# A change to a kernel

A Trainium2 kernel in Tile for eight cores. Each change is traced through the code before it is run; then its result is given, and at the end why.

## The inputs

From the reference program:

~~~python
kernel_name = 'mk_recurrent_d1_jaxref_r2_ae2d22'
~~~

The reference program's inputs, by name, type and shape, before any split over the cores:

~~~text
L0_attn_x: bfloat16 [4, 1024, 1024]
L0_attn_wq: bfloat16 [1024, 1024]
L0_attn_wk: bfloat16 [256, 1024]
L0_attn_wv: bfloat16 [256, 1024]
L0_attn_wo: bfloat16 [1024, 1024]
L0_ffn_in_gamma: bfloat16 [1024]
L0_ffn_in_beta: bfloat16 [1024]
L0_ffn_agg_w: bfloat16 [1024, 1024]
L0_ffn_agg_b: bfloat16 [1024]
L0_ffn_pn_gamma: bfloat16 [1024]
L0_ffn_pn_beta: bfloat16 [1024]
L0_ffn_d1_w: bfloat16 [1024, 4096]
L0_ffn_d1_b: bfloat16 [4096]
L0_ffn_d2_w: bfloat16 [4096, 1024]
L0_ffn_d2_b: bfloat16 [1024]
L0_ffn_bc_w: bfloat16 [1024, 1024]
L0_ffn_bc_b: bfloat16 [1024]
L0_ffn_gate_w: bfloat16 [1024, 1024]
L0_ffn_gate_b: bfloat16 [1024]
L0_ffn_out_gamma: bfloat16 [1024]
L0_ffn_out_beta: bfloat16 [1024]
~~~

## The kernel

This version passes the check below.

~~~python
import ml_dtypes
import numpy as np
import concourse.bass as bass
from concourse import mybir
from concourse import dve_ops
from concourse.libnrt import ArmIdentity
from concourse.kernels.custom_comms.operand import get_peer_info
from concourse.masks import make_identity
BF = mybir.dt.bfloat16
F32 = mybir.dt.float32
OP = mybir.AluOpType
AF = mybir.ActivationFunctionType
AX = mybir.AxisListType
ENG = mybir.EngineType
GROUPS = [list(range(8))]
ISQ = float(1.0 / np.sqrt(32.0))
ARM_PA = {a.logical: a.pa for a in (ArmIdentity(k, n=128) for k in range(128))}
ALL8 = ("core_a", "core_b", "hbm")
def input_shard_spec():
    return {
        "L0_attn_x": (("core_a", "core_b"), None, None),
        "L0_attn_wq": ("hbm", None),
        "L0_attn_wk": ("hbm", None),
        "L0_attn_wv": ("hbm", None),
        "L0_attn_wo": ("hbm", None),
        "L0_ffn_agg_w": (None, "hbm"),
        "L0_ffn_agg_b": ("hbm",),
        "L0_ffn_d1_w": (None, ALL8),
        "L0_ffn_d1_b": (ALL8,),
        "L0_ffn_d2_w": (ALL8, None),
        "L0_ffn_bc_w": (None, "hbm"),
        "L0_ffn_bc_b": ("hbm",),
        "L0_ffn_gate_w": (None, "hbm"),
        "L0_ffn_gate_b": ("hbm",),
        "L0_ffn_out_gamma": ("hbm",),
        "L0_ffn_out_beta": ("hbm",),
    }
def _tables():
    hd = 32
    theta = 1.0 / 10000.0 ** (np.arange(0, hd, 2, dtype=np.float32) / hd)
    fr = np.arange(1024, dtype=np.float32)[:, None] * theta[None, :]
    cos, sin = np.cos(fr), np.sin(fr)
    cT = np.repeat(cos.T, 2, axis=0)
    sT = np.repeat(sin.T, 2, axis=0)
    cT = np.tile(cT, (4, 1)).astype(np.float32)
    sT = np.tile(sT, (4, 1)).astype(np.float32)
    R = np.zeros((128, 128), np.float32)
    for i in range(64):
        R[2 * i + 1, 2 * i] = -1.0
        R[2 * i, 2 * i + 1] = 1.0
    W = np.zeros((128, 2, 2, 128), np.float32)
    for s in range(2):
        for q in range(128):
            k = s * 64 + q % 64 + 1
            W[q, s, 0, :] = np.where(np.arange(128) < k, -32768.0, 0.0)
            W[q, s, 1, :] = np.where(np.arange(128) >= k, 1.0, 0.0)
    W = W.reshape(128, 512)
    oh = np.zeros((8, 128, 4), np.float32)
    for r in range(8):
        oh[r, :, r // 2] = 1.0
    return cT, sT, R, W, oh
def kernel(tc, ins, outs):
    nc = tc.nc
    out = outs[0]
    V, A, G, PE, SP = nc.vector, nc.scalar, nc.gpsimd, nc.tensor, nc.sync
    cT, sT, R, W, oh = _tables()
    t_cos = nc.inline_tensor(cT, name="t_cos")
    t_sin = nc.inline_tensor(sT, name="t_sin")
    t_R = nc.inline_tensor(R.astype(ml_dtypes.bfloat16), name="t_R")
    t_W = nc.inline_tensor(W.astype(ml_dtypes.bfloat16), name="t_W")
    pad = np.zeros((2, 32, 1024), ml_dtypes.bfloat16)
    pad[0, 0, :] = 1.0
    t_pad = nc.inline_tensor(pad, name="t_pad")
    t_oh = nc.inline_tensor(oh, name="t_oh")
    recv = [nc.dram_tensor(f"recv_out{c}", [4, 256, 1024], BF) for c in range(4)]
    x = ins["L0_attn_x"][0]
    with (
        tc.sbuf_pool(name="const", bufs=1) as cp,
        tc.sbuf_pool(name="work", bufs=2) as wp,
        tc.psum_pool(name="psb", bufs=3) as pb,
        tc.psum_pool(name="psa", bufs=1) as pa,
        tc.psum_pool(name="psf", bufs=1) as pf,
        tc.manual_schedule(),
    ):
        TORD = [7, 6, 5, 4, 3, 2, 1, 0]
        xr = cp.tile([128, 8, 1024], BF, name="xr", tag="big")
        wkraw = cp.tile([128, 1024], BF, name="wkraw")
        A.dma_start(out=wkraw[:], in_=ins["L0_attn_wk"][:, :])
        for t in TORD:
            SP.dma_start(out=xr[:, t, :], in_=x[t * 128:(t + 1) * 128, :])
        wqraw = cp.tile([128, 4, 1024], BF, name="wqraw", tag="braw")
        for m in range(4):
            SP.dma_start(out=wqraw[:, m, :], in_=ins["L0_attn_wq"][m * 128:(m + 1) * 128, :])
        wvraw = cp.tile([128, 1024], BF, name="wvraw")
        A.dma_start(out=wvraw[:], in_=ins["L0_attn_wv"][:, :])
        Rb = cp.tile([128, 128], BF, name="Rb")
        A.dma_start(out=Rb[:], in_=t_R[:, :])
        pid = nc.sync.partition_id()
        hoff = (pid % 2) * 512
        ooff = 512 - (pid % 2) * 512
        ones_row = cp.tile([1, 128], BF, name="ones_row")
        V.memset(ones_row[:], 1.0)
        mhalf = cp.tile([128, 8], F32, name="mhalf")
        V.memset(mhalf[:], -0.5)
        ident = cp.tile([128, 128], BF, name="ident")
        make_identity(nc, ident[:])
        ones_f = cp.tile([128, 128], F32, name="ones_f")
        V.memset(ones_f[:], 1.0 / 1024.0)
        def colvec(nm, n):
            tl = cp.tile([128, n], BF, name="cv_" + nm)
            SP.dma_start(out=tl[:], in_=ins["L0_ffn_" + nm].rearrange("(k p) -> p k", p=128))
            return tl
        def load_w(nm, k):
            a = ins["L0_ffn_" + nm]
            tl = cp.tile([128, k, a.shape[1]], BF, name="w_" + nm, tag="w_" + nm.replace("bc", "agg"))
            SP.dma_start(out=tl[:], in_=a.rearrange("(k p) n -> p k n", p=128))
            return tl
        ing, inb = colvec("in_gamma", 8), colvec("in_beta", 8)
        aggw = load_w("agg_w", 8)
        aggb = colvec("agg_b", 4)
        cosT = cp.tile([128, 1024], F32, name="cosT")
        SP.dma_start(out=cosT[:], in_=t_cos[:, :])
        sinT = cp.tile([128, 1024], F32, name="sinT")
        SP.dma_start(out=sinT[:], in_=t_sin[:, :])
        ohs = cp.tile([128, 4], F32, name="ohs")
        SP.dma_start(out=ohs[:], in_=t_oh[bass.ds(pid, 1), :, :].rearrange("o p b -> p (o b)"))
        png, pnb = colvec("pn_gamma", 8), colvec("pn_beta", 8)
        d1b, d2b = colvec("d1_b", 4), colvec("d2_b", 8)
        d1w = load_w("d1_w", 8)
        kaug = cp.tile([128, 4, 1024], BF, name="kaug")
        qaug = cp.tile([128, 8, 1024], BF, name="qaug")
        for r in range(2):
            SP.dma_start(out=kaug[64 * r + 32:64 * r + 64, :, :],
                         in_=t_pad[0, :, :].rearrange("p (x q) -> p x q", x=1).to_broadcast([32, 4, 1024]))
            SP.dma_start(out=qaug[64 * r + 32:64 * r + 64, :, :],
                         in_=t_pad[1, :, :].rearrange("p (x q) -> p x q", x=1).to_broadcast([32, 8, 1024]))
        Wb = cp.tile([128, 512], BF, name="Wb")
        SP.dma_start(out=Wb[:], in_=t_W[:, :])
        UL = Wb[:].rearrange("p (s w i) -> p s w i", s=2, w=2)
        d2w = load_w("d2_w", 4)
        late = {}
        gw = late["gw"] = load_w("gate_w", 8)
        rows = late["rows"] = cp.tile([1, 2, 512], BF, name="rows")
        SP.dma_start(out=rows[:, 0, :], in_=ins["L0_ffn_gate_b"].rearrange("(o n) -> o n", o=1))
        SP.dma_start(out=rows[:, 1, :], in_=ins["L0_ffn_bc_b"].rearrange("(o n) -> o n", o=1))
        def tpose(blocks, pool=None, tag="b"):
            pt = (pool or pb).tile([128, len(blocks) * 128], BF, name="pt", tag=tag)
            for i, b in enumerate(blocks):
                PE.transpose(pt[:, i * 128:(i + 1) * 128], b, ident[:])
            return pt
        wkT = cp.tile([128, 8, 128], BF, name="wkT")
        wvT = cp.tile([128, 8, 128], BF, name="wvT")
        wqT = cp.tile([128, 8, 512], BF, name="wqT", tag="bT")
        xnT = cp.tile([128, 8, 1024], BF, name="xnT")
        mv = cp.tile([128, 8, 2], F32, name="mv")
        rstd = cp.tile([128, 8], F32, name="rstd")
        def wq_tp(m):
            pt = tpose([wqraw[:, m, k * 128:(k + 1) * 128] for k in range(8)])
            A.copy(out=wqT[:, :, m * 128:(m + 1) * 128], in_=pt[:].rearrange("p (k o) -> p k o", k=8))
        wsrc = cp.tile([128, 512], BF, name="wsrc")
        G.memset(wsrc[:], 0.0)
        def warm(n):
            ps = pf.tile([128, 512], F32, name="warm", tag="f")
            for i in range(n):
                PE.matmul(ps[:], lhsT=wsrc[:, 0:128], rhs=wsrc[:], start=True, stop=True)
        def stats(t):
            st = wp.tile([128, 2, 6], F32, name="st", bufs=3)
            for i in range(2):
                V.bn_stats(out=st[:, i, :], in_=xr[:, t, i * 512:(i + 1) * 512])
            V.bn_aggr(out=mv[:, t, :], in_=st[:])
            ve = wp.tile([128, 1], F32, name="ve", bufs=3)
            V.tensor_scalar(out=ve[:], in0=mv[:, t, 1:2], scalar1=1e-5, scalar2=None, op0=OP.add)
            G.tensor_tensor(out=rstd[:, t:t + 1], in0=ve[:], in1=mhalf[:, 0:1], op=OP.pow)
        def norm(t):
            xn = wp.tile([128, 1024], BF, name="xn")
            V.tensor_scalar(out=xn[:], in0=xr[:, t, :], scalar1=mv[:, t, 0:1], scalar2=rstd[:, t:t + 1],
                            op0=OP.subtract, op1=OP.mult)
            pt = tpose([xn[:, k * 128:(k + 1) * 128] for k in range(8)])
            A.copy(out=xnT[:, :, t * 128:(t + 1) * 128], in_=pt[:].rearrange("p (k q) -> p k q", k=8))
        def rsqrt(dst, src, n, eps):
            ve2 = wp.tile([128, n], F32, name="ve2")
            V.tensor_scalar(out=ve2[:], in0=src, scalar1=eps, scalar2=None, op0=OP.add)
            G.tensor_tensor(out=dst, in0=ve2[:], in1=mhalf[:, 0:n], op=OP.pow)
        def ln_cols(src2, nb, gam, bet, dst):
            V.tensor_tensor(out=src2[:, 1], in0=src2[:, 0], in1=src2[:, 0], op=OP.mult)
            yield
            ps = lnreg[:, 0:16 * nb]
            PE.matmul(ps, lhsT=ones_f[:], rhs=src2[:].rearrange("p s k b -> p (s k b)"), start=False, stop=True,
                      skip_group_check=True)
            yield
            mm = wp.tile([128, 2, nb], F32, name="mm")
            V.tensor_reduce(out=mm[:], in_=ps.rearrange("p (s k b) -> p s b k", s=2, k=8), axis=AX.X, op=OP.add)
            V.memset(ps, 0.0)
            va = wp.tile([128, nb], F32, name="va")
            V.tensor_tensor(out=va[:], in0=mm[:, 0, :], in1=mm[:, 0, :], op=OP.mult)
            V.tensor_tensor(out=va[:], in0=mm[:, 1, :], in1=va[:], op=OP.subtract)
            rs = wp.tile([128, nb], F32, name="rs")
            rsqrt(rs[:], va[:], nb, 1e-6)
            tt = wp.tile([128, 8, nb], F32, name="lntt")
            V.tensor_tensor(out=tt[:], in0=src2[:, 0], in1=mm[:, 0:1, :].to_broadcast([128, 8, nb]), op=OP.subtract)
            yield
            V.tensor_tensor(out=tt[:], in0=tt[:], in1=rs[:].rearrange("p (o b) -> p o b", o=1).to_broadcast([128, 8, nb]), op=OP.mult)
            V.tensor_tensor(out=tt[:], in0=tt[:], in1=gam[:].rearrange("p (k o) -> p k o", o=1).to_broadcast([128, 8, nb]), op=OP.mult)
            V.tensor_tensor(out=dst, in0=tt[:], in1=bet[:].rearrange("p (k o) -> p k o", o=1).to_broadcast([128, 8, nb]), op=OP.add)
            yield
        def gather_all(dst, src, expected=5000):
            with tc.collective(replica_groups=GROUPS, shared_outs=[dst], sems=1) as cc:
                inc = cc.remote_dma_broadcast_einops(dst, src, remote_sem=cc.sems[0], repeat="R p f -> S p R f")
                cc.wait_inc(cc.sems[0], inc, acquire=[dst], expected_ns=expected)
        fq = []
        cur = [None]
        def fstep():
            if cur[0] is None:
                if not fq:
                    return False
                cur[0] = fq.pop(0)
            if next(cur[0], "end") == "end":
                cur[0] = None
            return True
        def fdrain():
            while fstep():
                pass
        def urgent(g):
            fq.insert(0, g)
        accb = pa.tile([128, 512], F32, name="accb", tag="acc")
        V.memset(accb[:, 396:512], 0.0)
        lnreg, dreg, ereg = accb[:, 396:460], accb[:, 460:476], accb[:, 476:508]
        def ffn():
            xl = cp.tile([128, 2, 8, 1], F32, name="xl")
            V.tensor_copy(out=xl[:, 0], in_=xnT[:, :, 1023:1024])
            xln = cp.tile([128, 8, 1], BF, name="xln")
            yield from ln_cols(xl, 1, ing, inb, xln[:])
            ps = dreg[:, 0:4]
            for m in range(4):
                for k in range(8):
                    PE.matmul(ps[:, m:m + 1], lhsT=aggw[:, k, m * 128:(m + 1) * 128], rhs=xln[:, k, :],
                              start=False, stop=(k == 7), skip_group_check=True)
            yield
            th0 = cp.tile([128, 4], F32, name="th0")
            V.tensor_tensor(out=th0[:], in0=ps, in1=aggb[:], op=OP.add)
            V.memset(ps, 0.0)
            thall = cp.tile([128, 8, 4], F32, name="thall")
            gather_all(thall[:], th0[:])
            for _ in range(GAP):
                yield
            T2 = cp.tile([128, 2, 8, 4], F32, name="T2")
            thv = thall[:].rearrange("p (b h) m -> p h m b", h=2)
            for h in range(2):
                V.tensor_copy(out=T2[:, 0, 4 * h:4 * h + 4, :], in_=thv[:, h])
            for step in range(4):
                tb = wp.tile([128, 8, 4], BF, name="tb")
                yield from ln_cols(T2, 4, png, pnb, tb[:])
                ps = dreg.rearrange("p (a b) -> p a b", b=4)
                for m in range(4):
                    for k in range(8):
                        PE.matmul(ps[:, m, :], lhsT=d1w[:, k, m * 128:(m + 1) * 128], rhs=tb[:, k, :],
                                  start=False, stop=(k == 7), skip_group_check=True)
                yield
                hb = wp.tile([128, 4, 4], F32, name="hb")
                V.tensor_tensor(out=hb[:], in0=ps, in1=d1b[:].rearrange("p (k o) -> p k o", o=1).to_broadcast([128, 4, 4]), op=OP.add)
                V.memset(ps, 0.0)
                hg = wp.tile([128, 4, 4], BF, name="hg")
                A.activation(out=hg[:], in_=hb[:], func=AF.Gelu)
                yield
                yield
                ps = ereg.rearrange("p (a b) -> p a b", b=4)
                for mo in range(8):
                    for k in range(4):
                        PE.matmul(ps[:, mo, :], lhsT=d2w[:, k, mo * 128:(mo + 1) * 128], rhs=hg[:, k, :],
                                  start=False, stop=(k == 3), skip_group_check=True)
                yield
                part = cp.tile([128, 32], F32, name=f"part{step}")
                V.tensor_copy(out=part[:], in_=ps.rearrange("p k b -> p (k b)"))
                V.memset(ps, 0.0)
                allp = cp.tile([128, 8, 32], F32, name=f"allp{step}")
                gather_all(allp[:], part[:])
                for _ in range(GAP):
                    yield
                red = wp.tile([128, 8, 4], F32, name="red")
                V.tensor_reduce(out=red[:].rearrange("p k b -> p (k b)"), in_=allp[:].rearrange("p r f -> p f r"), axis=AX.X, op=OP.add)
                V.tensor_tensor(out=red[:], in0=red[:], in1=d2b[:].rearrange("p (k o) -> p k o", o=1).to_broadcast([128, 8, 4]), op=OP.add)
                V.tensor_tensor(out=T2[:, 0], in0=T2[:, 0], in1=red[:], op=OP.add)
            sel = wp.tile([128, 8, 4], F32, name="sel")
            V.tensor_tensor(out=sel[:], in0=T2[:, 0], in1=ohs[:].rearrange("p (o b) -> p o b", o=1).to_broadcast([128, 8, 4]), op=OP.mult)
            tsel = wp.tile([128, 8], F32, name="tsel")
            V.tensor_reduce(out=tsel[:], in_=sel[:], axis=AX.X, op=OP.add)
            trep = wp.tile([128, 8, 128], BF, name="trep", tag="xn")
            V.tensor_copy(out=trep[:], in_=tsel[:].rearrange("p (k o) -> p k o", o=1).to_broadcast([128, 8, 128]))
            yield
            bch = cp.tile([128, 512], BF, name="bch")
            def bc_gen():
                ps = pf.tile([128, 512], F32, name="bcps", tag="f")
                for k in range(8):
                    PE.matmul(ps[:], lhsT=trep[:, k, :], rhs=late["bcw"][:, k, :], start=(k == 0), stop=False)
                    if k % 3 == 2:
                        yield
                PE.matmul(ps[:], lhsT=ones_row[:], rhs=late["rows"][:, 1, :], start=False, stop=True)
                A.mul(out=bch[:], in_=ps[:], mul=0.5)
                late["bch"] = True
            og, ob, xh = late["og"], late["ob"], late["xh"]
            G.tensor_scalar(out=og[:], in0=og[:], scalar1=0.5, scalar2=None, op0=OP.mult)
            G.tensor_scalar(out=ob[:], in0=ob[:], scalar1=0.5, scalar2=None, op0=OP.mult)
            urgent(bc_gen())
            while "bch" not in late or late.get("gated", 0) < 8:
                yield
            yield
            oo = late["oo"]
            st2 = cp.tile([128, 8, 2], F32, name="st2")
            nmr = cp.tile([128, 8], F32, name="nmr")
            V.scalar_tensor_tensor(out=nmr[:], in0=mv[:, :, 0], scalar=-1.0, in1=rstd[:], op0=OP.mult, op1=OP.mult)
            def bn(t):
                st = wp.tile([128, 6], F32, name="st6")
                V.bn_stats(out=st[:], in_=oo[:, t, :])
                V.bn_aggr(out=st2[:, t, :], in_=st[:])
            prev = None
            for t in TORD2:
                xnh = wp.tile([128, 512], BF, name="xnh")
                A.activation(out=xnh[:], in_=xh[:, t, :], func=AF.Identity, scale=rstd[:, t:t + 1], bias=nmr[:, t:t + 1])
                o1 = wp.tile([128, 512], BF, name="o1")
                V.scalar_tensor_tensor(out=o1[:], in0=oo[:, t, :], scalar=1.0, in1=bch[:], op0=OP.add, op1=OP.mult)
                G.tensor_tensor(out=oo[:, t, :], in0=o1[:], in1=xnh[:], op=OP.add)
                yield
                if prev is not None:
                    bn(prev)
                prev = t
                yield
            bn(prev)
            stall = cp.tile([128, 8, 16], F32, name="stall")
            gather_all(stall[:], st2[:].rearrange("p t s -> p (t s)"))
            for _ in range(GAP):
                yield
            stsel = cp.tile([128, 16, 8], F32, name="stsel")
            V.tensor_tensor(out=stsel[:].rearrange("p f (b h) -> p f b h", h=2), in0=stall[:].rearrange("p (b h) f -> p f b h", h=2),
                            in1=ohs[:].rearrange("p (x b y) -> p x b y", x=1, y=1).to_broadcast([128, 16, 4, 2]), op=OP.mult)
            stsum = cp.tile([128, 16], F32, name="stsum")
            V.tensor_reduce(out=stsum[:], in_=stsel[:], axis=AX.X, op=OP.add)
            ssv = stsum[:].rearrange("p (t s) -> p t s", s=2)
            gm = cp.tile([128, 8], F32, name="gm")
            gd = cp.tile([128, 8], F32, name="gd")
            gv = cp.tile([128, 8], F32, name="gv")
            V.tensor_scalar(out=gm[:], in0=ssv[:, :, 0], scalar1=0.5, scalar2=None, op0=OP.mult)
            V.tensor_tensor(out=gd[:], in0=st2[:, :, 0], in1=gm[:], op=OP.subtract)
            V.tensor_tensor(out=gd[:], in0=gd[:], in1=gd[:], op=OP.mult)
            V.scalar_tensor_tensor(out=gv[:], in0=ssv[:, :, 1], scalar=0.5, in1=gd[:], op0=OP.mult, op1=OP.add)
            grs = cp.tile([128, 8], F32, name="grs")
            rsqrt(grs[:], gv[:], 8, 1e-6)
            yield
            yield
            ngm = cp.tile([128, 8], F32, name="ngm")
            V.scalar_tensor_tensor(out=ngm[:], in0=gm[:], scalar=-1.0, in1=grs[:], op0=OP.mult, op1=OP.mult)
            us = []
            for t in TORD2:
                u = wp.tile([128, 512], BF, name="u", bufs=4)
                A.activation(out=u[:], in_=oo[:, t, :], func=AF.Identity, scale=grs[:, t:t + 1], bias=ngm[:, t:t + 1])
                G.tensor_tensor(out=u[:], in0=u[:], in1=og[:], op=OP.mult)
                G.tensor_tensor(out=u[:], in0=u[:], in1=ob[:], op=OP.add)
                us.append((t, u))
                yield
                if len(us) == 3:
                    silu(oo, *us.pop(0))
                yield
            while us:
                yield
                silu(oo, *us.pop(0))
            late["gate"] = True
        def silu(oo, t, u):
            th = wp.tile([128, 512], BF, name="th")
            A.activation(out=th[:], in_=u[:], func=AF.Tanh)
            V.scalar_tensor_tensor(out=oo[:, t, :], in0=th[:], scalar=1.0, in1=u[:], op0=OP.add, op1=OP.mult)
        def late_loads():
            late["bcw"] = load_w("bc_w", 8)
        def late_loads2():
            xh = late["xh"] = cp.tile([128, 8, 512], BF, name="xh")
            SP.dma_start(out=xh[:], in_=x.rearrange("(t p) f -> p t f", p=128)[:, :, bass.ds(hoff, 512)])
            og = late["og"] = cp.tile([128, 512], BF, name="og")
            ob = late["ob"] = cp.tile([128, 512], BF, name="ob")
            SP.dma_start(out=og[:], in_=ins["L0_ffn_out_gamma"].rearrange("(o n) -> o n", o=1).to_broadcast([128, 512]))
            SP.dma_start(out=ob[:], in_=ins["L0_ffn_out_beta"].rearrange("(o n) -> o n", o=1).to_broadcast([128, 512]))
        def late_loads3():
            woraw = late["woraw"] = cp.tile([128, 4, 2, 512], BF, name="woraw", tag="braw")
            wov = ins["L0_attn_wo"].rearrange("(m p) f -> p m f", p=128)
            SP.dma_start(out=woraw[:, :, 0, :], in_=wov[:, :, bass.ds(hoff, 512)])
            SP.dma_start(out=woraw[:, :, 1, :], in_=wov[:, :, bass.ds(ooff, 512)])
        def proj(wT_of_k, c, dst, pool, tag, pool2, tag2):
            cs = slice(c * 512, (c + 1) * 512)
            ps = pool.tile([128, 512], F32, name="pj", tag=tag)
            for k in range(8):
                PE.matmul(ps[:], lhsT=wT_of_k(k), rhs=xnT[:, k, cs], start=(k == 0), stop=(k == 7))
                if k == 3:
                    yield
            raw = wp.tile([128, 512], BF, name="qraw")
            A.copy(out=raw[:], in_=ps[:])
            t1 = wp.tile([128, 512], F32, name="t1")
            G.tensor_tensor(out=t1[:], in0=raw[:], in1=cosT[:, cs], op=OP.mult)
            yield
            ps2 = pool2.tile([128, 512], F32, name="pj2", tag=tag2)
            PE.matmul(ps2[:], lhsT=Rb[:], rhs=raw[:], start=True, stop=True)
            t2 = wp.tile([128, 512], F32, name="t2")
            V.tensor_tensor(out=t2[:], in0=ps2[:], in1=sinT[:, cs], op=OP.mult)
            qn = wp.tile([128, 512], BF, name="qn")
            G.tensor_tensor(out=qn[:], in0=t1[:], in1=t2[:], op=OP.add)
            dst(qn, cs)
        def k_store(qn, cs):
            for m in range(4):
                for s in range(2):
                    SP.dma_start(out=kaug[64 * s:64 * s + 32, m, cs], in_=qn[32 * m:32 * m + 32, :])
        def kproj(c):
            return proj(lambda k: wkT[:, k, :], c, k_store, pf, "f", pb, "b")
        def qproj(m, c, pool2, tag2):
            def q_store(qn, cs):
                for r in range(4):
                    SP.dma_start(out=qaug[64 * (r % 2):64 * (r % 2) + 32, 2 * m + r // 2, cs], in_=qn[32 * r:32 * r + 32, :])
                late["q", m, c] = True
            return proj(lambda k: wqT[:, k, m * 128:(m + 1) * 128], c, q_store, pf, "f", pool2, tag2)
        V1 = cp.tile([128, 8, 4, 33], BF, name="V1")
        G.memset(V1[:, :, :, 32:33], 1.0)
        def vproj(hf):
            ps = pb.tile([128, 512], F32, name="pv", tag="b")
            for i in range(4):
                t = hf * 4 + i
                for k in range(8):
                    PE.matmul(ps[:, i * 128:(i + 1) * 128], lhsT=xnT[:, k, t * 128:(t + 1) * 128],
                              rhs=wvT[:, k, :], start=(k == 0), stop=(k == 7))
            A.copy(out=V1[:, hf * 4:hf * 4 + 4, :, 0:32],
                   in_=ps[:].rearrange("p (t m d) -> p t m d", t=4, m=4))
        def w_tp(raw_, dst):
            pt = tpose([raw_[:, k * 128:(k + 1) * 128] for k in range(8)])
            A.copy(out=dst[:].rearrange("p k o -> p (k o)"), in_=pt[:])
        GAP = 4
        TORD2 = [6, 7, 4, 5, 2, 3, 0, 1]
        ffn_gen = ffn()
        k1, q0, k0, q1 = kproj(1), qproj(0, 1, pb, "b"), kproj(0), qproj(1, 1, pb, "b")
        adv = lambda g: (lambda: next(g, None))
        side = {
            2: [lambda: wq_tp(0)],
            3: [lambda: w_tp(wvraw, wvT)],
            5: [adv(k1), adv(k1)],
            7: [adv(q0), adv(q0)],
            8: [adv(k1)],
            9: [lambda: vproj(1), adv(q0)],
        }
        warm(8)
        w_tp(wkraw, wkT)
        warm(10)
        for i in range(10):
            if i < 8:
                stats(TORD[i])
            if i >= 2:
                norm(TORD[i - 2])
            if i in (2, 3, 4):
                warm(3)
            if i >= 3:
                next(ffn_gen)
            for f in side.get(i, []):
                f()
        next(k0)
        next(k0)
        wq_tp(1)
        next(k0, None)
        next(ffn_gen)
        vproj(0)
        next(ffn_gen)
        next(q1)
        next(q1)
        next(ffn_gen)
        wq_tp(2)
        next(q1, None)
        next(ffn_gen)
        wq_tp(3)
        next(ffn_gen)
        def gate_mm(t):
            if "oo" not in late:
                late["oo"] = cp.tile([128, 16, 512], BF, name="oo", tag="big")
            oo = late["oo"]
            ps = pf.tile([128, 512], F32, name="gps", tag="f")
            for k in range(8):
                PE.matmul(ps[:], lhsT=xnT[:, k, t * 128:(t + 1) * 128], rhs=late["gw"][:, k, :], start=(k == 0), stop=False)
                if k % 3 == 2:
                    yield
            PE.matmul(ps[:], lhsT=ones_row[:], rhs=late["rows"][:, 0, :], start=False, stop=True)
            A.activation(out=oo[:, t, :], in_=ps[:], func=AF.Tanh, scale=0.5)
            late["gated"] = late.get("gated", 0) + 1
        def wo_tp(m):
            if "woT" not in late:
                late["woT"] = cp.tile([128, 8, 512], BF, name="woT", tag="bT")
            woT, woraw = late["woT"], late["woraw"]
            pt = tpose([woraw[:, m, k // 4, (k % 4) * 128:(k % 4 + 1) * 128] for k in range(8)], pf, "f")
            A.copy(out=woT[:, :, m * 128:(m + 1) * 128], in_=pt[:].rearrange("p (k o) -> p k o", k=8))
            yield
        for m in (2, 3):
            fq.append(qproj(m, 1, pf, "f"))
        fq += [gate_mm(t) for t in TORD2]
        fq += [qproj(m, 0, pf, "f") for m in range(4)]
        fq += [wo_tp(m) for m in range(4)]
        def to_partner(cc, dst, src):
            for arm in tc.SwitchCoreId([ENG.Pool], n=128):
                r = arm.logical % 8
                info = get_peer_info(arm.pa, ARM_PA[arm.logical - r + (r ^ 1)])
                nb = bin(info.peer_dma_mask).count("1")
                cc.remote_dma(dst, src, remote_sem=cc.sems[0], pid=info.peer_pid,
                              routing_id=info.peer_routing_id, dma_engine_mask=info.peer_dma_mask)
                cc.wait_inc(cc.sems[0], nb, acquire=[dst], expected_ns=4000)
        S_TILES = {
            0: [[(0, 0, 128, 0, True), (1, 0, 256, 128, True)]],
            1: [[(2, 0, 384, 0, True)], [(3, 0, 512, 0, True)]],
            2: [[(4, 0, 512, 0, False)], [(5, 0, 512, 0, False)], [(4, 512, 128, 0, True), (5, 512, 256, 128, True)]],
            3: [[(6, 0, 512, 0, False)], [(6, 512, 384, 0, True)], [(7, 0, 512, 0, False)], [(7, 512, 512, 0, True)]],
        }
        def s_units(c, p):
            m = p // 2
            while ("q", m, 1 if c >= 2 else 0) not in late:
                fstep()
            mneg = wp.tile([128, 2, 2], BF, name="mneg", bufs=3)
            mxc = wp.tile([128, 2, 2, 2], F32, name="mxc") if c >= 2 else None
            for ci, chunk in enumerate(S_TILES[c]):
                ps = pb.tile([128, 2, 512], F32, name="S", tag="b")
                for t, k0, n, off, last in chunk:
                    for r in range(2):
                        PE.matmul(ps[:, r, off:off + n], lhsT=qaug[64 * r:64 * r + 64, p, t * 128:(t + 1) * 128],
                                  rhs=kaug[64 * r:64 * r + 64, m, k0:k0 + n], start=True, stop=not last,
                                  skip_group_check=True)
                    if last:
                        for s in range(2):
                            for r in range(2):
                                PE.matmul(ps[:, r, off + n - 128 + 64 * s:off + n], lhsT=UL[64 * r:64 * r + 64, s, 0, :],
                                          rhs=UL[64 * r:64 * r + 64, s, 1, 64 * s:128], start=False, stop=(s == 1),
                                          skip_group_check=True)
                for t, k0, n, off, last in chunk:
                    q = t - 2 * c
                    dst = mxc[:, k0 // 512, :, q:q + 1] if c >= 2 else mneg[:, :, q:q + 1]
                    V.tensor_reduce(out=dst, in_=ps[:, :, off:off + n], axis=AX.X, op=OP.max, negate=True)
                if ci == len(S_TILES[c]) - 1:
                    if c >= 2:
                        V.tensor_tensor(out=mneg[:], in0=mxc[:, 0], in1=mxc[:, 1], op=OP.min)
                    for r in range(2):
                        for qt in range(2):
                            q0 = c * 256 + qt * 128
                            (A if c == 0 and r else SP).dma_start(out=qaug[64 * r + 32:64 * r + 33, p, q0:q0 + 128],
                                                                  in_=mneg[:, r, qt:qt + 1])
                yield
        acc3 = accb[:, 0:396].rearrange("p (i t r d) -> p i t r d", i=3, t=2, r=2)
        pvq = []
        def t_units(i, c, p):
            m = p // 2
            acc = acc3[:, i % 3]
            for kp in range(c + 1):
                diag = kp == c
                n = 384 if diag else 512
                ps = pb.tile([128, 2, 512], F32, name="ST", tag="b")
                for jj in range(2):
                    j = 2 * kp + jj
                    q0 = c * 256 + (128 if diag and jj else 0)
                    N = 128 if diag and jj else 256
                    for r in range(2):
                        PE.matmul(ps[:, r, 256 * jj:256 * jj + N], lhsT=kaug[64 * r:64 * r + 64, m, j * 128:(j + 1) * 128],
                                  rhs=qaug[64 * r:64 * r + 64, p, q0:q0 + N], start=True, stop=not diag,
                                  skip_group_check=True)
                    if diag:
                        for s in range(2):
                            for r in range(2):
                                iw = 64 + 64 * s
                                PE.matmul(ps[:, r, 256 * jj:256 * jj + iw], lhsT=UL[64 * r:64 * r + 64, s, 1, :],
                                          rhs=UL[64 * r:64 * r + 64, s, 0, 0:iw], start=False, stop=(s == 1),
                                          skip_group_check=True)
                P = wp.tile([128, 2, 512], BF, name="P", bufs=5)
                A.activation(out=P[:, :, 0:n], in_=ps[:, :, 0:n], func=AF.Exp, scale=ISQ)
                pvq.append((c, p, kp, P, acc))
                yield
        ystate = {}
        def pv(c, p, kp, P, acc):
            m = p // 2
            diag = kp == c
            for jj in range(2):
                j = 2 * kp + jj
                for r in range(2):
                    for qt in range(2):
                        if diag and jj == 1 and qt == 0:
                            continue
                        off = 256 if (diag and jj) else 256 * jj + 128 * qt
                        PE.matmul(acc[:, qt, r, :], lhsT=P[:, r, off:off + 128], rhs=V1[:, j, m, :],
                                  start=(j == 0 and r == 0 and qt == 0), stop=(j == 2 * c + qt),
                                  skip_group_check=True)
            if not diag:
                return
            if p == 0:
                ystate[c] = wp.tile([128, 2, 512], BF, name="ytok")
            rl = wp.tile([128, 2, 2, 1], F32, name="rl")
            V.reciprocal(out=rl[:], in_=acc[:, :, :, 32:33])
            V.tensor_tensor(out=ystate[c][:, :, 64 * p:64 * p + 64].rearrange("p t (r d) -> p t r d", r=2),
                            in0=acc[:, :, :, 0:32], in1=rl[:].to_broadcast([128, 2, 2, 32]), op=OP.mult)
            if p == 7:
                finish_group(c)
        pend, sent = [], []
        clock = [0]
        late_at = {2: late_loads2, 4: late_loads, 6: late_loads3}
        def finish_group(c):
            def gen():
                ytok = ystate[c]
                pt = pf.tile([128, 4, 2, 128], BF, name="pty", tag="f")
                for m in range(4):
                    for t in range(2):
                        PE.transpose(pt[:, m, t, :], ytok[:, t, m * 128:(m + 1) * 128], ident[:])
                yT = late["oo"][:, 8 + 2 * c:10 + 2 * c, :].rearrange("p a b -> p (a b)").rearrange("p (m q) -> p m q", m=4)
                A.copy(out=yT.rearrange("p m q -> p (m q)"), in_=pt[:].rearrange("p m t q -> p (m t q)"))
                yTo = cp.tile([128, 4, 256], BF, name=f"yTo{c}")
                with tc.collective(replica_groups=GROUPS, shared_outs=[yTo[:]], sems=1, alternate_barrier_sems=True) as cc:
                    to_partner(cc, yTo[:], yT)
                pend.append((clock[0], c, yT, yTo))
                yield
            urgent(gen())
        ov = out.rearrange("b (t p) f -> b p t f", p=128)
        def out_group(c, yT, yTo):
            xh, oo, woT = late["xh"], late["oo"], late["woT"]
            fin = wp.tile([128, 2, 512], BF, name="fin")
            for tt in range(2):
                t = 2 * c + tt
                ps = pf.tile([128, 512], F32, name="wops", tag="f")
                for k in range(8):
                    src = yT if k < 4 else yTo
                    PE.matmul(ps[:], lhsT=src[:, k % 4, tt * 128:(tt + 1) * 128], rhs=woT[:, k, :], start=(k == 0), stop=(k == 7))
                    if k % 3 == 2:
                        yield
                sg = wp.tile([128, 512], BF, name="sg")
                V.tensor_tensor(out=sg[:], in0=ps[:], in1=oo[:, t, :], op=OP.mult)
                V.tensor_tensor(out=fin[:, tt, :], in0=sg[:], in1=xh[:, t, :], op=OP.add)
                yield
            rv = recv[c].rearrange("b (t p) f -> b p t f", p=128)
            with tc.collective(replica_groups=GROUPS, shared_outs=[recv[c][:]], sems=1, alternate_barrier_sems=True) as cc:
                for arm in tc.SwitchCoreId([ENG.Pool], n=128):
                    r = arm.logical % 8
                    if r:
                        info = get_peer_info(arm.pa, ARM_PA[arm.logical - r])
                        cc.remote_dma(rv[r // 2, :, :, (r % 2) * 512:(r % 2) * 512 + 512],
                                      fin[:], remote_sem=cc.sems[0], pid=info.peer_pid,
                                      routing_id=info.peer_routing_id, dma_engine_mask=info.peer_dma_mask)
                    else:
                        cc.wait_entry_barrier(synchronizes=[recv[c][:]])
                        tot = 0
                        for q in range(1, 8):
                            tot += bin(get_peer_info(ARM_PA[arm.logical + q], arm.pa).peer_dma_mask).count("1")
                        cc.wait_inc(cc.sems[0], tot, acquire=[recv[c][:]], expected_ns=8000)
            sent.append((clock[0], c, fin))
        def store_group(c, fin):
            rows = slice(c * 256, c * 256 + 256)
            with tc.If(pid == 0):
                SP.dma_start(out=ov[0, :, 2 * c:2 * c + 2, 0:512], in_=fin[:])
                SP.dma_start(out=out[0, rows, 512:1024], in_=recv[c][0, :, 512:1024])
                SP.dma_start(out=out[1:4, rows, :], in_=recv[c][1:4, :, :])
        def post(final=False):
            if pend and "gate" in late and (final or clock[0] - pend[0][0] >= 5):
                fq.insert(0, out_group(*pend.pop(0)[1:]))
            if sent and (final or clock[0] - sent[0][0] >= 8):
                store_group(*sent.pop(0)[1:])
        its = [(c, p) for c in (3, 2, 1, 0) for p in range(8)]
        def s_stream():
            for i, (c, p) in enumerate(its):
                for _ in s_units(c, p):
                    yield
                done[0] = i
        def t_stream():
            for i, (c, p) in enumerate(its):
                need = i + (1 if c >= 2 else 3)
                while done[0] < min(need, len(its) - 1):
                    next(ss, None)
                yield from t_units(i, c, p)
        done = [-1]
        ss, ts = s_stream(), t_stream()
        while True:
            clock[0] += 1
            live = False
            for h in range(2):
                next(ss, None)
                if next(ts, "end") != "end":
                    live = True
                if h == 0:
                    if pvq and pvq[0][0] == 0:
                        pv(*pvq.pop(0))
                    fstep()
                next(ffn_gen, None)
            while len(pvq) > (1 if live else 0):
                last = pvq[0][2] == pvq[0][0]
                pv(*pvq.pop(0))
                if last and live and len(pvq) <= 2:
                    break
            fstep()
            next(ffn_gen, None)
            if clock[0] in late_at:
                late_at[clock[0]]()
            post()
            if not live:
                break
        for _ in ffn_gen:
            fstep()
        fdrain()
        while pend or sent:
            post(True)
            fdrain()
~~~

## The check

Each version is built for the chip and then run in the instruction-level simulator with its race detector on. The run must end, and the outputs must be finite and agree with the reference within bounds. A version can fail by a data race, a semaphore race, a deadlock, NaN or inf, wrong values, a read of memory that it has not written, or a refusal by the build. The simulator fills memory that was never written with NaN and refuses most reads of bytes that still belong to an earlier tile. Tile gives a tile its slot at its first write; tiles of one tag take their slots in the order in which the code first writes them, while other ready work may be reordered; a deadlock over slots is found when the kernel is built. The race detector takes semaphore waits and drains, with what follows from them, as order. Queue order serves between TensorE's matmuls and transposes, except in the row-tile case below; on another engine it does not order a compute instruction's write after an earlier compute instruction's read, whatever the distance. It also counts as data races, when nothing orders them, two engines on one PSUM bank and 32-partition quadrant, reads included; two matmuls from different row tiles of one tiling mode into one bank and quadrant; and two Pool instructions in which different Q7 cores both read or both write the same 16 partitions, the cores being counted from each operand's start partition. A wait on an engine's compute instruction covers its earlier compute instructions. Most reads of SBUF or PSUM bytes last written under another tensor's name are refused, padding included.

## Change 1, to the kernel above

~~~diff
--- before.py
+++ after.py
@@ -68,8 +68,8 @@
     t_sin = nc.inline_tensor(sT, name="t_sin")
     t_R = nc.inline_tensor(R.astype(ml_dtypes.bfloat16), name="t_R")
     t_W = nc.inline_tensor(W.astype(ml_dtypes.bfloat16), name="t_W")
-    pad = np.zeros((2, 32, 1024), ml_dtypes.bfloat16)
-    pad[0, 0, :] = 1.0
+    pad = np.zeros((32, 1024), ml_dtypes.bfloat16)
+    pad[0, :] = 1.0
     t_pad = nc.inline_tensor(pad, name="t_pad")
     t_oh = nc.inline_tensor(oh, name="t_oh")
     recv = [nc.dram_tensor(f"recv_out{c}", [4, 256, 1024], BF) for c in range(4)]
@@ -89,8 +89,9 @@
         for t in TORD:
             SP.dma_start(out=xr[:, t, :], in_=x[t * 128:(t + 1) * 128, :])
         wqraw = cp.tile([128, 4, 1024], BF, name="wqraw", tag="braw")
-        for m in range(4):
+        def wq_load(m):
             SP.dma_start(out=wqraw[:, m, :], in_=ins["L0_attn_wq"][m * 128:(m + 1) * 128, :])
+        wq_load(0)
         wvraw = cp.tile([128, 1024], BF, name="wvraw")
         A.dma_start(out=wvraw[:], in_=ins["L0_attn_wv"][:, :])
         Rb = cp.tile([128, 128], BF, name="Rb")
@@ -115,6 +116,7 @@
             tl = cp.tile([128, k, a.shape[1]], BF, name="w_" + nm, tag="w_" + nm.replace("bc", "agg"))
             SP.dma_start(out=tl[:], in_=a.rearrange("(k p) n -> p k n", p=128))
             return tl
+        late = {}
         ing, inb = colvec("in_gamma", 8), colvec("in_beta", 8)
         aggw = load_w("agg_w", 8)
         aggb = colvec("agg_b", 4)
@@ -122,27 +124,32 @@
         SP.dma_start(out=cosT[:], in_=t_cos[:, :])
         sinT = cp.tile([128, 1024], F32, name="sinT")
         SP.dma_start(out=sinT[:], in_=t_sin[:, :])
+        wq_load(1)
         ohs = cp.tile([128, 4], F32, name="ohs")
         SP.dma_start(out=ohs[:], in_=t_oh[bass.ds(pid, 1), :, :].rearrange("o p b -> p (o b)"))
-        png, pnb = colvec("pn_gamma", 8), colvec("pn_beta", 8)
-        d1b, d2b = colvec("d1_b", 4), colvec("d2_b", 8)
-        d1w = load_w("d1_w", 8)
         kaug = cp.tile([128, 4, 1024], BF, name="kaug")
         qaug = cp.tile([128, 8, 1024], BF, name="qaug")
         for r in range(2):
             SP.dma_start(out=kaug[64 * r + 32:64 * r + 64, :, :],
-                         in_=t_pad[0, :, :].rearrange("p (x q) -> p x q", x=1).to_broadcast([32, 4, 1024]))
-            SP.dma_start(out=qaug[64 * r + 32:64 * r + 64, :, :],
-                         in_=t_pad[1, :, :].rearrange("p (x q) -> p x q", x=1).to_broadcast([32, 8, 1024]))
+                         in_=t_pad[:, :].rearrange("p (x q) -> p x q", x=1).to_broadcast([32, 4, 1024]))
         Wb = cp.tile([128, 512], BF, name="Wb")
         SP.dma_start(out=Wb[:], in_=t_W[:, :])
         UL = Wb[:].rearrange("p (s w i) -> p s w i", s=2, w=2)
-        d2w = load_w("d2_w", 4)
-        late = {}
-        gw = late["gw"] = load_w("gate_w", 8)
-        rows = late["rows"] = cp.tile([1, 2, 512], BF, name="rows")
-        SP.dma_start(out=rows[:, 0, :], in_=ins["L0_ffn_gate_b"].rearrange("(o n) -> o n", o=1))
-        SP.dma_start(out=rows[:, 1, :], in_=ins["L0_ffn_bc_b"].rearrange("(o n) -> o n", o=1))
+        png, pnb = colvec("pn_gamma", 8), colvec("pn_beta", 8)
+        d1b, d2b = colvec("d1_b", 4), colvec("d2_b", 8)
+        d1w = load_w("d1_w", 8)
+        def q_pad(p):
+            for r in range(2):
+                G.memset(qaug[64 * r + 32:64 * r + 64, p, :], 0.0)
+        def load_d2():
+            wq_load(2)
+            late["d2w"] = load_w("d2_w", 4)
+        def load_gate():
+            wq_load(3)
+            late["gw"] = load_w("gate_w", 8)
+            rows = late["rows"] = cp.tile([1, 2, 512], BF, name="rows")
+            SP.dma_start(out=rows[:, 0, :], in_=ins["L0_ffn_gate_b"].rearrange("(o n) -> o n", o=1))
+            SP.dma_start(out=rows[:, 1, :], in_=ins["L0_ffn_bc_b"].rearrange("(o n) -> o n", o=1))
         def tpose(blocks, pool=None, tag="b"):
             pt = (pool or pb).tile([128, len(blocks) * 128], BF, name="pt", tag=tag)
             for i, b in enumerate(blocks):
@@ -266,7 +273,7 @@
                 ps = ereg.rearrange("p (a b) -> p a b", b=4)
                 for mo in range(8):
                     for k in range(4):
-                        PE.matmul(ps[:, mo, :], lhsT=d2w[:, k, mo * 128:(mo + 1) * 128], rhs=hg[:, k, :],
+                        PE.matmul(ps[:, mo, :], lhsT=late["d2w"][:, k, mo * 128:(mo + 1) * 128], rhs=hg[:, k, :],
                                   start=False, stop=(k == 3), skip_group_check=True)
                 yield
                 part = cp.tile([128, 32], F32, name=f"part{step}")
@@ -397,15 +404,19 @@
             PE.matmul(ps2[:], lhsT=Rb[:], rhs=raw[:], start=True, stop=True)
             t2 = wp.tile([128, 512], F32, name="t2")
             V.tensor_tensor(out=t2[:], in0=ps2[:], in1=sinT[:, cs], op=OP.mult)
+            if dst is None:
+                G.tensor_tensor(out=kn[:, cs], in0=t1[:], in1=t2[:], op=OP.add)
+                return
             qn = wp.tile([128, 512], BF, name="qn")
             G.tensor_tensor(out=qn[:], in0=t1[:], in1=t2[:], op=OP.add)
             dst(qn, cs)
-        def k_store(qn, cs):
+        kn = cp.tile([128, 1024], BF, name="kn")
+        def k_store():
             for m in range(4):
                 for s in range(2):
-                    SP.dma_start(out=kaug[64 * s:64 * s + 32, m, cs], in_=qn[32 * m:32 * m + 32, :])
+                    SP.dma_start(out=kaug[64 * s:64 * s + 32, m, :], in_=kn[32 * m:32 * m + 32, :])
         def kproj(c):
-            return proj(lambda k: wkT[:, k, :], c, k_store, pf, "f", pb, "b")
+            return proj(lambda k: wkT[:, k, :], c, None, pf, "f", pb, "b")
         def qproj(m, c, pool2, tag2):
             def q_store(qn, cs):
                 for r in range(4):
@@ -455,19 +466,25 @@
                 f()
         next(k0)
         next(k0)
-        wq_tp(1)
+        q_pad(0)
         next(k0, None)
+        k_store()
         next(ffn_gen)
         vproj(0)
+        load_d2()
+        wq_tp(1)
         next(ffn_gen)
         next(q1)
         next(q1)
         next(ffn_gen)
+        q_pad(1)
+        q_pad(2)
+        next(q1, None)
+        load_gate()
+        next(ffn_gen)
         wq_tp(2)
-        next(q1, None)
         next(ffn_gen)
         wq_tp(3)
-        next(ffn_gen)
         def gate_mm(t):
             if "oo" not in late:
                 late["oo"] = cp.tile([128, 16, 512], BF, name="oo", tag="big")
@@ -510,6 +527,8 @@
             m = p // 2
             while ("q", m, 1 if c >= 2 else 0) not in late:
                 fstep()
+            if c == 3 and 1 <= p < 6:
+                q_pad(p + 2)
             mneg = wp.tile([128, 2, 2], BF, name="mneg", bufs=3)
             mxc = wp.tile([128, 2, 2, 2], F32, name="mxc") if c >= 2 else None
             for ci, chunk in enumerate(S_TILES[c]):
@@ -592,7 +611,7 @@
                 finish_group(c)
         pend, sent = [], []
         clock = [0]
-        late_at = {2: late_loads2, 4: late_loads, 6: late_loads3}
+        late_at = {3: late_loads2, 5: late_loads, 7: late_loads3}
         def finish_group(c):
             def gen():
                 ytok = ystate[c]
~~~

### Trace

**Step 1. Hunks, in order.**
- `pad` becomes (32, 1024), with row 0 ones and the rest zeros.
- The `wqraw` load becomes `wq_load(m)`. Index 0 is loaded at once, 1 after `sinT`, 2 in `load_d2`, 3 in `load_gate`. Tag "braw".
- `late = {}` moves up. The `kaug` pad DMA reads `t_pad[:, :]`. The `qaug` pad DMA goes, and `q_pad(p)` is a Pool memset of rows 32..63 and 96..127. `png`, `pnb`, `d1b`, `d2b` and `d1w` load after `Wb`.
- `d2w`, `gw` and `rows` become deferred loads under `late`; the `ffn` matmul reads `late["d2w"]`.
- With `dst` None, `proj` writes `kn[:, cs]`. `k_store()` sends whole 1024-column rows.
- The prologue is reordered. `s_units` calls `q_pad(p + 2)` for c = 3. `late_at` becomes 3, 5, 7.

**Step 2. Pad contents.** `kaug[64 * r + 32:64 * r + 64, :, :]` takes 32 rows of `t_pad`, broadcast over x to [32, 4, 1024]. Row 32 is 1 and rows 33..63 are 0, as before. The shapes agree.

**Step 3. Are all pads of `qaug` written before a read?** The matmul in `s_units` reads `qaug[64 * r:64 * r + 64, p, ...]`, pads included. The prologue writes p = 0, 1, 2. Under `if c == 3 and 1 <= p < 6`, trip p = 1 writes 3, p = 3 writes 5 and p = 5 writes 7. So 3 to 7 are covered, each two trips ahead. `its` begins with c = 3, and `ss` is the single generator that runs `s_units`, in order. `t_stream` reads p = i only once `done[0]` is at least i + 1. Each memset spans all 1024 columns, so groups c = 2, 1, 0 find their pads too. No pad is read unwritten.

**Step 4. Does a memset wipe a max row?** The row-32 DMA `out=qaug[64 * r + 32:64 * r + 33, p, q0:q0 + 128]` is issued in `s_units(c, p)`, after `q_pad(p)` in code order. These are overlapping bytes of one tile, so Tile orders the DMA after the memset. `q_store` writes only rows 0..31 and 64..95. The row survives.

**Step 5. Pool legality and Q7 cores.** The memset operands start at partitions 32 and 96, each with 32 partitions, in SBUF; no PSUM is involved. Counted from the start partition, cores 0 and 1 write 32..63, and cores 0 and 1 again write 96..127. Do two Pool instructions with different cores write the same bytes? The r = 0 and r = 1 memsets are disjoint, and each p is a different column range. No other Pool instruction reads or writes `qaug`.

The neighbours on the queue are the `t1` multiply of `k0` before `q_pad(0)` and the add into `kn` after it. Both are full-height operands in other tiles. In partitions 32..47 they use core 2 while the memset uses core 0. If the Pool rule is applied to partitions whatever the address, that pair would be counted when nothing orders it. If it needs the same memory, as a data race does, nothing overlaps. The Trainium skill's GPSIMD page describes the hazard as stale data: a Pool instruction reading what a different core wrote in the preceding one. That does not occur here, because the readers of `qaug` are TensorE. The residual risk is the wording.

**Step 6. `kn` and `k_store`.** `k1` yields twice, is advanced twice at i = 5 and ends at i = 8, writing columns 512..1023. `k0` gets `next(k0)` twice, then `next(k0, None)`, writing 0..511. `k_store()` follows that line, so both halves are written before it. Its eight DMAs move [32, 1024] to [32, 1024]. `kn` is created before any generator body that uses it runs, and it is never rewritten. `S` and `ST` read `kaug` afterwards.

**Step 7. `wqraw` slices.** `wq_tp(0)` runs at i = 2, after `wq_load(0)`. `wq_tp(1)` runs after `load_d2`, and slice 1 was loaded after `sinT`. `wq_tp(2)` and `wq_tp(3)` both follow `load_gate`, by which point 2 and 3 are issued. `q1` starts after `wq_tp(1)`; `qproj` with m = 2, 3 starts from `fq`, after both transposes. Each load precedes its read.

**Step 8. `d2w`, `gw`, `rows`.** `ffn` nexts: seven for i = 3..9, then five in the prologue, the same total as before. `load_d2` comes after the eighth. The first `late["d2w"]` read comes after yields 4 + 1 + 4 + 4 + 1 + 2 = 16, so on the 17th next. `gate_mm` runs only from `fq`, which is filled after `load_gate`. The keys exist and the loads come earlier in trace order.

**Step 9. Shifted late loads.** `ffn` touches `late["og"]` after 9 + 48 + 1 = 58 yields, on the 59th next. Twelve are spent, and each clock gives three, so this falls about clock 16, well after 3 and 5. `wo_tp` sits behind 2·3 + 8·3 + 4·3 = 42 `fstep` calls. Two run each clock, and the forced ones in c = 3 stop once `qproj(3, 1)` ends, within the first six. So 42 lies far past clock 7. The first `finish_group` also comes later, and it uses `late["oo"]`, which `gate_mm` creates.

**Step 10. Slots and deadlock.** "braw" goes from `wqraw` to `woraw`, whose DMA waits for the four transposes, all traced earlier. `load_d2` sits behind `k_store` on SP. `k_store` needs `kn`, which needs `xnT`, `wkT`, `Rb` and the tables, all loaded earlier. The deferred loads wait on nothing behind them. Tag "f" has one slot: `k0` closes before `q1` opens, and `q_pad` and the loads take no PSUM. There is no cycle.

**Step 11. Space.** Growth is `kn`, 2048 bytes per partition. Large constant tiles:
- xr/oo 16384, wkraw and wvraw 4096, braw 8192, Rb + ident + ones_row + ones_f 1280
- agg 8192, cos/sin 8192, d1w 8192, kaug 8192, qaug 16384, Wb 1024, d2w 8192, gw 8192, rows 2048
- wkT/wvT 4096, bT 8192, xnT 16384, V1 2112, wsrc 1024, allp 4096, bch 1024
- xh 8192, og/ob 2048, yTo 8192, stall/stsel 1024, kn 2048

These sum to 156992. Work tiles: xn 4096, qraw 2048, t1/t2 8192, qn 2048, P 10240, ytok 4096, fin 4096, and xnh, o1, u, th, sg 12288, giving 47104. Small tiles add about 4000. The total is near 208100, below about 212,800 (about 208 KiB). It fits, with a few KiB spare.

**Step 12. Weighing.** Data flow, indices, slot order and generator counts all close. The riskiest new access is the Pool memset of pad rows. The line `if c == 3 and 1 <= p < 6:` closes its coverage, and code order before the `mneg` DMA closes the overwrite. What remains open is the Pool core rule, if it ignores addresses, which would show as a data race. The forecast is a pass.

Verdict before the run: it passes the check (chance of passing: 70 in 100).

### Result

The version passed the check.

## Why change 1 passed

A near version read memory that it had not written, or went out of bounds:

~~~text
concourse.bass_interp.WorkerFailure: Worker process crashed during simulation: 1 (exit code 1), 2 (exit code 1), 3 (exit code 1), 4 (exit code 1), 5 (exit code 1), 6 (exit code 1), 7 (exit code 1), 8 (exit code 1)
Worker 1 raised RuntimeError: Attempt to read data for sbuf tensor qaug_157 (id: 23) accessed memory that's partially uninitialized
(The other workers' errors are in this exception's `raised`, and on stderr.)
~~~

From that version to this one:

~~~diff
--- before.py
+++ after.py
@@ -479,4 +479,5 @@
         next(ffn_gen)
         q_pad(1)
+        q_pad(2)
         next(q1, None)
         load_gate()
@@ -527,4 +528,6 @@
             while ("q", m, 1 if c >= 2 else 0) not in late:
                 fstep()
+            if c == 3 and 1 <= p < 6:
+                q_pad(p + 2)
             mneg = wp.tile([128, 2, 2], BF, name="mneg", bufs=3)
             mxc = wp.tile([128, 2, 2, 2], F32, name="mxc") if c >= 2 else None
@@ -610,5 +613,4 @@
         clock = [0]
         late_at = {3: late_loads2, 5: late_loads, 7: late_loads3}
-        pads = [2, 3, 4, 5, 6, 7]
         def finish_group(c):
             def gen():
@@ -702,6 +704,4 @@
             fstep()
             next(ffn_gen, None)
-            if pads:
-                q_pad(pads.pop(0))
             if clock[0] in late_at:
                 late_at[clock[0]]()
~~~

The riskiest point is the first read of pad rows 32..63 and 96..127, which `q_pad` now fills instead of a DMA. The S matmul in `s_units` reads `qaug[64 * r:64 * r + 64, p, ...]`, pads included.

In clock 1, `t_stream` needs `done[0] >= 1`. Each c = 3 unit yields four times, so the ninth resume of `ss` sets `done[0] = 1` and already issues the first chunk of p = 2. The prologue's `q_pad(2)` stands before that; `q_pad(p + 2)` for p = 1..5 covers 3..7, two trips ahead.

The near version had only `q_pad(0)` and `q_pad(1)` in its prologue and ran `q_pad(pads.pop(0))` at the end of each clock. So `q_pad(2)` came after p = 2's first reads. The message names `qaug_157`, "partially uninitialized"; that fits data rows written by `q1` and unwritten pads. The message does not name the instruction, but by count p = 2 is the only slice read ahead of its fill. p = 3 starts in clock 3, after the near version's `q_pad(3)` at the end of clock 2, and each later slice starts two clocks after the one before it, against one fill per clock. So `q_pad(2)` in the prologue is the deciding addition.

The rule, from the check and the message: the bytes that a matmul reads must be written before it reads them in program order. The kernel before change 1 filled all of `qaug`'s pads by DMA ahead of the prologue.

On a chip. No chip run of this version is shown, and a pass in the simulator leaves that open.

The trace in hindsight. The forecast was right. Step 3 decided it: the prologue covers p = 0, 1, 2 and the `if` covers 3..7. Recounts agree: 12 prologue `ffn` nexts, the 17th and 59th nexts, 42 `fstep` calls, 156992 and 47104 bytes. Step 3 did not run clock 1, where p = 2 is first read, and step 12 credits coverage to the `if` line alone though p = 2 rests on the prologue. Step 11's small tiles were estimated; the build settles that everything fits. Step 5's doubt about different Q7 cores on the same partitions in unrelated tiles is settled for this run: no race was reported. Whether addresses or waits are the reason is not shown.

To carry over. When an up-front fill becomes per-slice fills spread through interleaved generators, count the forced `next` calls in the first clock and check that each slice is filled before the earliest read of it in code order.
